# A change to a kernel

A Trainium2 kernel in raw Bass. Each change is traced through the code before it is run; then its result is given, and at the end why.

## The inputs

From the reference program:

~~~python
kernel_name = 'mk_conv_seq_d2_conv_nhwc512_r4_d6e3ec'
~~~

The reference program's inputs, by name, type and shape:

~~~text
x: float32 [8, 32, 32, 128]
L0_conv_ln_scale: float32 [128]
L0_conv_ln_bias: float32 [128]
L0_conv_w_qkv: float32 [128, 384]
L0_conv_b_qkv: float32 [384]
L0_conv_w_out: float32 [128, 128]
L0_conv_b_out: float32 [128]
L1_conv_Win: float32 [128, 128]
L1_conv_b_in: float32 [128]
L1_conv_Wq: float32 [128, 128]
L1_conv_Wk: float32 [128, 128]
L1_conv_Wv: float32 [128, 128]
L1_conv_g1: float32 [128]
L1_conv_be1: float32 [128]
L1_conv_g2: float32 [128]
L1_conv_be2: float32 [128]
L1_conv_Wf1: float32 [128, 256]
L1_conv_bf1: float32 [256]
L1_conv_Wf2: float32 [256, 128]
L1_conv_bf2: float32 [128]
L1_conv_Wout: float32 [128, 128]
L1_conv_bout: float32 [128]
~~~

## The kernel

This version passes the check below. Parts that the changes do not touch are left out, as marked.

~~~python
# ... lines 1 to 5 stand in the diff
T = SIDE * SIDE
TILES = T // P
HALF = 512
HEADS, HD = 8, 16
PAIRS = HEADS // 2
PARTS = 3
ROWS1 = PARTS * 2 * HD
MROW = PARTS * HD
STEPS = PAIRS * TILES
POOL = 4
GRID = SIDE // POOL
POS = GRID * GRID
TOPK = 16
FF = 2 * C
SCALE = HD ** -0.5
SAFE_SQUARES = 60 / SCALE * 2 / 1.02
# ... lines 22 to 61 stand in the diff
    fp32, f32r, bf16, i32 = mybir.dt.float32, mybir.dt.float32r, mybir.dt.bfloat16, mybir.dt.int32
    ALU = mybir.AluOpType
    ACT = mybir.ActivationFunctionType
    AX = mybir.AxisListType
# ... lines 66 to 69 left out
    with ExitStack() as ctx:
        def sb(name, shape, dt=fp32):
            return ctx.enter_context(nc.sbuf_tensor(name, shape, dt))
        def sem(name):
            return ctx.enter_context(nc.semaphore(name))
# ... lines 75 to 77 left out
        wf2_s, wout_s = sb("wf2_s", [P, 2, C]), sb("wout_s", [P, C])
        cols = sb("cols", [P, 12])
        LNS, LNB, BQ, BK, G1, BE1, G2, BE2, BO, BF2 = (cols[:, i:i + 1] for i in (0, 1, 2, 3, 4, 5, 6, 7, 10, 11))
# ... lines 81 to 84 left out
        w2o = sb("w2o", [P, 2, C])
# ... lines 86 to 92 left out
        X, xn = sb("X", [P, TILES, C]), sb("xn", [P, TILES, C])
        xhT, xnT = sb("xhT", [P, T]), sb("xnT", [P, T])
        squares, head_mask_b = sb("squares", [P, 2, T], bf16), sb("head_mask_b", [P, 32], bf16)
        peak, prow, flag = sb("peak", [P, 1]), sb("prow", [1, 256]), sb("flag", [1, 1], i32)
        st0, ln0 = sb("st0", [P, TILES, 6]), [sb(f"ln0_{i}", [P, 8, TILES]) for i in range(2)]
        tokx_new, tokx = sb("tokx_new", [P, TILES, C]), sb("tokx", [P, TILES, C])
# ... lines 99 to 107 left out
        tok, tT, q1T = sb("tok", [P, TILES, C]), sb("tT", [P, T]), sb("q1T", [P, T])
        hT, that = sb("hT", [P, 2, T]), sb("that", [P, TILES, C])
        st1, ln1 = sb("st1", [P, TILES, 6]), sb("ln1", [P, 8, TILES])
# ... lines 111 to 123 left out
        E2T = hT[:, 1, :]
        Qt = q1h[:, 0:HALF].rearrange("p (j q) -> p j q", j=PAIRS)
        tok2T, tok2 = Y[:, :, :].rearrange("p t c -> p (t c)"), E2[:, :, :].rearrange("p (t g) k -> p t (g k)", t=TILES)
        k_ones = Y[0:1, :, :].rearrange("o t c -> o (t c)")
        S = ctx.enter_context(nc.psum_tensor("S", [P, 2, T], fp32))
        O = ctx.enter_context(nc.psum_tensor("O", [P, HALF], fp32))
        A = ctx.enter_context(nc.psum_tensor("A", [P, HALF], fp32))
        BC = [ctx.enter_context(nc.psum_tensor(f"BC{i}", [P, HALF], fp32)) for i in range(2)]
# ... lines 132 to 143 left out
        b_filled = [sem("b_filled"), sem("c_filled")]
        b_drained = [sem("b_drained"), sem("c_drained")]
        ln0_ready, xn_ready, that_ready = sem("ln0_ready"), sem("xn_ready"), sem("that_ready")
        before_done = sem("before_done")
        att_done = sem("att_done")
        after_done = sem("after_done")
# ... lines 150 to 153 left out
        stack_in = [sem(f"stack_in{j}") for j in range(PAIRS)]
# ... lines 155 to 173 left out
        def b_after(n, k):
            return b_turn_of[n, k] + 1
# ... lines 176 to 305 left out
        def _(pool):
# ... lines 307 to 309 left out
            def step(n, ins):
                ins.then_inc(consts, 1)
                pool.wait_ge(consts, n)
# ... lines 313 to 327 left out
            def normalise(n):
                wait(ln0_ready, n + 1)
                if n == 1:
                    wait(first_filled, 2)
                else:
                    wait(a_filled, a_after(n - 1, "xn", 1))
                ln = ln0[n % 2]
                for t in range(TILES):
                    ins = pool.tensor_scalar(xn[:, t, :], X[:, t, :], ln[:, 0, t:t + 1], ln[:, 1, t:t + 1],
                                             ALU.subtract, ALU.mult)
                ins.then_inc(xn_ready, 1)
            def place_v(n, j):
                if n == 0:
                    wait(first_dve, 6)
                else:
                    wait(a_drained, a_after(n, "v", 1))
                    wait(pv_done, STEPS * (n - 1) + TILES * (j + 1))
# ... lines 345 to 347 left out
            def means_share(n):
                wait(fold_added, 3)
                wait(ln0_ready, n + 1)
                if n > 0:
                    wait(tokx_moved, n)
                for t in range(TILES):
                    ins = pool.tensor_scalar(tokx_new[:, t, :], win_sum[:, :], ln0[n % 2][:, 0, t:t + 1], None, ALU.mult)
                ins.then_inc(means_ready, 1)
            def square(n):
                wait(a_drained, a_after(n, "k", 1))
                for i, part in enumerate((qh, kh)):
                    ins = pool.tensor_tensor(squares[:, i, :], part[:, :].bitcast(fp32), part[:, :].bitcast(fp32), ALU.mult)
                ins.then_inc(squares_ready, 1)
            def q1_rest(n):
                for h in range(2):
                    wait(b_drained[h], b_after(n, K_Q1 + h))
# ... lines 364 to 369 left out
            def image(n):
                if n > 0:
                    place_v(n, 3)
                    wait(b_drained[1], b_after(n - 1, K_TOK + 1))
                    wait(a_drained, a_after(n, "tokx", 1))
# ... lines 375 to 395 left out
        def _(pe):
            def b_turn(n, k):
                if b_turn_of[n, k] > 0:
                    pe.wait_ge(b_drained[k % 2], b_turn_of[n, k])
                return BC[k % 2], b_filled[k % 2]
            def b_ready(n, k):
                pe.wait_ge(b_drained[k % 2], b_after(n, k))
            def a_turn(n, use, i):
                if a_turn_of[n, use, i] > 0:
                    pe.wait_ge(a_drained, a_turn_of[n, use, i])
            def sums_of_squares(bank, filled):
                for i in range(2):
                    for h in range(2):
                        r = 32 * (2 * i + h)
                        mm = pe.matmul(bank[r:r + 32, :], head_mask_b[:, :], squares[:, i, h * HALF:(h + 1) * HALF],
# ... lines 411 to 418 stand in the diff
                        mm = pe.transpose(A[:, t * P:(t + 1) * P], xn[:, 4 * h + t, :], ident[:, :])
                    mm.then_inc(a_filled, 1)
                if s in AT_Q + AT_K:
                    c, h = (0, AT_Q.index(s)) if s in AT_Q else (C, AT_K.index(s))
                    a_turn(n, "k" if c else "q", h)
                    pe.matmul(A[:, :], wqkv_s[:, c:c + C], half(xnT, h), start=True, stop=True).then_inc(a_filled, 1)
                if s in AT_V:
                    a_turn(n, "v", AT_V.index(s))
                    by_token(A, a_filled, [(xnT, wqkv_s[:, 2 * C:3 * C])], AT_V.index(s))
                if s in AT_TOKX:
                    a_turn(n, "tokx", AT_TOKX.index(s))
                    by_token(A, a_filled, [(xhT, win_s[:, :])], AT_TOKX.index(s))
                if s == AT_BOUND:
# ... lines 432 to 437 left out
            def row_maxima(n):
                for j in range(PAIRS):
                    pe.wait_ge(stack_in[j], 32 + 16 * STACK_DMAS * (n + 1))
                if n > 0:
                    pe.wait_ge(probs_ready, 2 * STEPS * n)
                pe.sem_inc(pe_passed, 1)
                with pe.Fori(0, TILES) as t:
                    pe.wait_ge(tile_copied, TILES * n + t + 1)
                    for h in range(HEADS):
                        pe.wait_ge(max_drained, MAX_TILES * n + HEADS * t + h + 1)
                        r = 64 * (h % 2)
                        for c in range(2):
                            mm = pe.matmul(S[:, h % 2, c * HALF:(c + 1) * HALF], Qt[r:r + MROW, h // 2, :],
                                           Ks[r:r + MROW, h // 2, c * HALF:(c + 1) * HALF], start=True, stop=True)
                        mm.then_inc(max_filled, 1)
# ... lines 453 to 457 left out
            def scores(n, s, c):
# ... lines 459 to 464 left out
                for a in range(2):
                    head = slice(64 * a, 64 * a + MROW + 1)
                    mm = pe.matmul(S[:, c, a * HALF:(a + 1) * HALF], Ks[head, j, kb * P:(kb + 1) * P],
                                   Qs[head, j, c * HALF:(c + 1) * HALF], start=True, stop=True)
                mm.then_inc(scores_ready, 1)
            def weighted(n, s):
                j, kb = s // TILES, s % TILES
                pe.wait_ge(probs_ready, 2 * STEPS * n + 2 * s + 2)
                if kb == 0:
                    pe.wait_ge(va_ready, PAIRS * n + j + 1)
                    if n > 0 or j > 0:
                        pe.wait_ge(o_turned, PAIRS * n + j)
                for a in range(2):
                    for c in range(2):
                        r = 32 * (2 * a + c)
                        mm = pe.matmul(O[r:r + 32, :], Va[:, kb, 2 * j + a, :], Pr[:, (STEPS * n + s) % 3, c, a * HALF:(a + 1) * HALF],
                                       start=(kb == 0), stop=(kb == TILES - 1))
                mm.then_inc(pv_done, 1)
            def turn4(bank, filled, src, h):
                for t in range(4):
                    mm = pe.transpose(bank[:, t * P:(t + 1) * P], src[:, 4 * h + t, :], ident[:, :])
                mm.then_inc(filled, 1)
            def by_token(bank, filled, pairs, h):
                for t in range(4):
                    c = (4 * h + t) * P
                    for i, (lhs, w) in enumerate(pairs):
                        mm = pe.matmul(bank[:, t * P:(t + 1) * P], lhs[:, c:c + P], w, start=(i == 0),
# ... lines 492 to 512 stand in the diff
                        mm = pe.matmul(bank[0:ROWS1, j * POS:(j + 1) * POS], wk3[:, j, :, :].rearrange("p a b -> p (a b)"),
                                       pooled[:, :], start=True, stop=True)
                    mm.then_inc(filled, 1)
# ... lines 516 to 522 stand in the diff
                        pe.wait_ge(q1_stacked, 16 * STACK1_DMAS * (n + 1))
                    for h in range(2):
# ... lines 525 to 588 stand in the diff
            pe.wait_ge(consts, 2)
            for _ in range(WAKE):
                pe.matmul(FIRST[4][:, 0:P], ident[:, :], ident[:, :], start=True, stop=True)
            for h in range(2):
                pe.wait_ge(xn_ready if h else half_xn, 1)
                turn4(FIRST[6 + h], first_filled, xn, h)
# ... lines 595 to 603 left out
            pe.transpose(BC[0][:, 2 * P:3 * P], wf2_s[:, 1, :], ident[:, :]).then_inc(folded, 1)
# ... lines 605 to 609 left out
            pe.matmul(BC[1][:, 2 * C:3 * C], wT[:, 2, :], wout_s[:, :], start=True, stop=True).then_inc(folded, 1)
# ... lines 611 to 613 left out
            pe.matmul(BC[0][:, 2 * C:3 * C], all_ones[:, :], win_s[:, :], start=True, stop=True).then_inc(folded, 1)
# ... lines 615 to 623 left out
            def image(n):
# ... lines 625 to 631 left out
                for s in range(STEPS):
# ... lines 633 to 637 left out
                    if n > 0:
                        before_tasks(n, STEPS + s)
                    if n + 1 < IMAGES:
                        before_tasks(n + 1, s)
                    if n > 1:
                        after_tasks(n - 2, STEPS + s)
                    if n > 0:
                        after_tasks(n - 1, s)
                weighted(n, STEPS - 2)
                weighted(n, STEPS - 1)
            image(0)
            pe.wait_ge(weights_in, 16 * WEIGHT_DMAS)
            pe.wait_ge(first_dve, FIRST_DVE)
            for n in range(1, IMAGES):
                image(n)
            for s in range(AFTER_END):
                for _ in range(WARM.get(s, 0)):
                    for a in range(2):
                        head = slice(64 * a, 64 * a + MROW + 1)
                        pe.matmul(S[:, 0, a * HALF:(a + 1) * HALF], Ks[head, 0, 0:P], Qs[head, 0, 0:HALF], start=True, stop=True)
                after_tasks(IMAGES - 2, STEPS + s)
                after_tasks(IMAGES - 1, s)
        @block.scalar
        def _(act):
            def drain_b(n, k):
                act.wait_ge(b_filled[k % 2], b_after(n, k))
                return BC[k % 2], b_drained[k % 2]
            def exps(n, s, c):
                g = STEPS * n + s
                act.wait_ge(scores_ready, 2 * g + c + 1)
                if c == 0 and g > 2:
# ... lines 669 to 705 stand in the diff
                        act.activation(hT[:, f, :], hT[:, f, :], ACT.Gelu).then_inc(gelu_ready, 1)
            act.wait_ge(fold_in, 16 * FOLD_DMAS)
# ... lines 708 to 720 left out
            act.activation(wT[:, :, :].rearrange("p a c -> p (a c)"), BC[0][:, 0:3 * P], ACT.Copy).then_inc(fold_copied, 1)
            for i, part in enumerate((qh, kh)):
                if i == 1:
                    act.wait_ge(folded, 2)
                    act.activation(wow[:, :], BC[1][:, 0:C], ACT.Copy)
                    act.activation(w2o[:, :, :].rearrange("p a c -> p (a c)"), BC[1][:, C:3 * C], ACT.Copy).then_inc(fold_copied, 1)
# ... lines 727 to 729 left out
            def image(n):
                for s in range(STEPS):
                    exps(n, s, 0)
                    exps(n, s, 1)
                    if n + 1 < IMAGES:
                        before_tasks(n + 1, s)
                    if n > 1:
                        after_tasks(n - 2, STEPS + s)
                    if n > 0:
                        after_tasks(n - 1, s)
            image(0)
            act.wait_ge(weights_in, 16 * WEIGHT_DMAS)
            for n in range(1, IMAGES):
                image(n)
            for s in range(AFTER_END):
                after_tasks(IMAGES - 2, STEPS + s)
                after_tasks(IMAGES - 1, s)
        @block.vector
        def _(dve):
            def step(own, ins):
                ins.then_inc(own[0], 1)
                own[2] += 1
                dve.wait_ge(own[0], own[1] + own[2])
            def drain_a(n, use, i):
                dve.wait_ge(a_filled, a_after(n, use, i))
# ... lines 755 to 764 stand in the diff
                dve.tensor_tensor(v, v_e, v_o, ALU.add)
                step(own, dve.tensor_tensor(d, m_e, m_o, ALU.subtract))
                dve.tensor_scalar(mean, mean, 0.5, None, ALU.mult)
                dve.tensor_scalar(v, v, 1.0 / C, eps, ALU.mult, ALU.add)
                step(own, dve.scalar_tensor_tensor(out=w, in0=d, scalar=0.25, in1=d, op0=ALU.mult, op1=ALU.mult))
                step(own, dve.tensor_tensor(v, v, w, ALU.add))
                dve.tensor_scalar(w, v, -0.5, None, ALU.mult)
                step(own, dve.tensor_scalar(y.bitcast(i32), v.bitcast(i32), -0.5, RSQRT_MAGIC, ALU.mult, ALU.add))
                for k in range(3):
                    step(own, dve.tensor_tensor(g, y, y, ALU.mult))
                    step(own, dve.tensor_tensor(d, g, w, ALU.mult))
                    ins = dve.scalar_tensor_tensor(out=y, in0=d, scalar=1.5, in1=y, op0=ALU.add, op1=ALU.mult)
                    if k < 2:
                        step(own, ins)
                if deviation:
                    step(own, ins)
                    ins = dve.tensor_tensor(ln[:, 6, :], v, y, ALU.mult)
                ins.then_inc(ready, 1)
            def drain_tokx(bank, ln, h):
                for i in range(4):
                    t = 4 * h + i
                    ins = dve.scalar_tensor_tensor(out=tokx_new[:, t, :], in0=bank[:, i * C:(i + 1) * C],
# ... lines 787 to 796 left out
            def bound(own, row):
# ... lines 798 to 804 left out
            def before_tasks(n, s):
                if s in AT_Q + AT_K:
# ... lines 807 to 810 left out
                    drain_a(n, "k" if s in AT_K else "q", h)
                    drain_qk(own_before, A[:, :], s in AT_K, h).then_inc(a_drained, 1)
                if s in AT_V:
                    dve.wait_ge(va_ready, PAIRS * n)
                    drain_a(n, "v", AT_V.index(s))
                    drain_v(A, AT_V.index(s)).then_inc(a_drained, 1)
                if s in AT_TOKX:
                    h = AT_TOKX.index(s)
                    dve.wait_ge(means_ready, n + 1)
                    drain_a(n, "tokx", h)
                    drain_tokx(A, ln0[n % 2], h).then_inc(a_drained, 1)
                if s == AT_BOUND:
                    drain_a(n, "bound", 0)
                    dve.tensor_reduce(peak[:, :], A[:, :], AX.X, ALU.max).then_inc(a_drained, 1)
                if s == AT_FLAG:
                    dve.wait_ge(mrow_in, 16 * HEADS * n)
                    drain_a(n, "flag", 0)
# ... lines 828 to 834 stand in the diff
                dve.sem_inc(dve_passed, 1)
                with dve.Fori(0, TILES) as t:
                    dve.wait_ge(max_filled, MAX_TILES * n + HEADS * t + 1)
                    for a in range(2):
                        head = slice(64 * a, 64 * a + MROW)
                        ins = dve.tensor_copy(Qt[head, :, :], Qs[head, :, bass.ds(t * P, P)].bitcast(fp32))
                    ins.then_inc(tile_copied, 1)
                    for h in range(HEADS):
                        dve.wait_ge(max_filled, MAX_TILES * n + HEADS * t + h + 2)
                        dve.tensor_reduce(mx[:, bass.ds(h * TILES + t, 1)], S[:, h % 2, :], AX.X, ALU.max)\
# ... lines 845 to 847 left out
            def divide_o(n, j):
                own = own_attention
                if n > 0 or j > 0:
                    dve.wait_ge(on_ready, PAIRS * n + j)
                dve.wait_ge(pv_done, STEPS * n + TILES * (j + 1))
                dve.transpose(OT[:, :, :].rearrange("p q e -> p (q e)"), O[:, :]).then_inc(o_turned, 1)
                dve.wait_ge(o_turned, PAIRS * n + j + 1)
                step(own, dve.reciprocal(rden[:, :].unsqueeze(2), OT[:, :, HD:HD + 1]))
                step(own, dve.tensor_tensor(OT[:, :, 0:HD], OT[:, :, 0:HD], rden[:, :].unsqueeze(2).to_broadcast([P, 16, HD]),
                                            ALU.mult))
# ... lines 858 to 866 stand in the diff
                                            ALU.subtract, ALU.mult)
# ... lines 868 to 882 stand in the diff
                        step(own, dve.tensor_reduce(fields.rearrange("p (y x) -> p y x", x=GRID),
# ... lines 884 to 890 stand in the diff
                        for a in range(2):
                            ins = dve.tensor_scalar(K1s[rows1, :, a, :], part[rows1, :, :].bitcast(fp32),
                                                    pair_mask[rows1, a:a + 1], None, ALU.mult)
                        return ins
# ... lines 895 to 898 left out
                    place(low, k1l).then_inc(drained, 1)
# ... lines 900 to 906 stand in the diff
                        bank, drained = drain_b(n, k)
                        ins = dve.tensor_reduce(r8[:, 2 * j + h:2 * j + h + 1], bank[:, :], AX.X, ALU.max)
                        if k < K_RT - 1:
                            ins.then_inc(drained, 1)
# ... lines 911 to 921 stand in the diff
                    step(own, dve.tensor_tensor(rsel[:, :], rB[:, :], ident[0:POS, 0:POS], ALU.mult))
                    step(own, dve.tensor_reduce(rcol[:, :], rsel[:, :], AX.X, ALU.add))
# ... lines 924 to 926 left out
                    step(own, dve.tensor_tensor(rgt[:, :], rgt[:, :], rsel[:, :], ALU.add))
# ... lines 928 to 934 stand in the diff
                                      mask.to_broadcast([P, HEADS, TOPK]), ALU.mult).then_inc(drained, 1)
                    bank, drained = drain_b(n, K_SELV)
# ... lines 937 to 943 stand in the diff
                        step(own, dve.tensor_reduce(m2[:, G * h:G * h + G], sc, AX.X, ALU.max))
# ... lines 945 to 951 stand in the diff
                        step(own, dve.tensor_reduce(den2[:, g], E2[:, g, :], AX.X, ALU.add))
# ... lines 953 to 972 stand in the diff
            dve.memset(all_ones[:, :], 1.0)
# ... lines 974 to 981 left out
            dve.tensor_copy(iota_f[:, :], iota_i[:, :]).then_inc(vsetup, 1)
# ... lines 983 to 989 stand in the diff
                if t == 3:
                    ins.then_inc(half_xn, 1)
            ins.then_inc(xn_ready, 1)
# ... lines 993 to 1004 left out
            dve.tensor_tensor(tok_bias[:, :], BC[0][:, 0:C], rows[:, 1, :], ALU.add).then_inc(fold_added, 1)
            dve.tensor_tensor(out_bias[:, :], BC[0][:, C:2 * C], rows[:, 2, :], ALU.add).then_inc(fold_added, 1)
            dve.tensor_copy(win_sum[:, :], BC[0][:, 2 * C:3 * C]).then_inc(fold_added, 1)
            dve.wait_ge(first_filled, 9)
            dve.tensor_reduce(peak[:, :], FIRST[4], AX.X, ALU.max).then_inc(first_dve, 1)
            dve.wait_ge(first_filled, 10)
            bound(own, FIRST[5][0:1, 0:P]).then_inc(first_dve, 1)
            assert own[2] == FIRST_STEPS
            dve.wait_ge(means_ready, 1)
            for h in range(2):
                dve.wait_ge(first_filled, 11 + h)
                drain_tokx(BC[h], ln0[0], h).then_inc(first_dve, 1)
            def image(n):
# ... lines 1018 to 1025 left out
                for s in range(STEPS):
# ... lines 1027 to 1030 left out
                    if n + 1 < IMAGES:
                        before_tasks(n + 1, s)
                    if n > 1:
                        after_tasks(n - 2, STEPS + s)
                    if n > 0:
                        after_tasks(n - 1, s)
                    if n == 0 and s == 0:
                        first_norm(1)
                    if s == AT_LN0 and n + 2 < IMAGES:
                        first_norm(n + 2)
                divide_o(n, PAIRS - 1)
            image(0)
            dve.wait_ge(weights_in, 16 * WEIGHT_DMAS)
            for n in range(1, IMAGES):
                image(n)
            for s in range(AFTER_END):
                after_tasks(IMAGES - 2, STEPS + s)
                after_tasks(IMAGES - 1, s)
_INS = ['x', 'L0_conv_ln_scale', 'L0_conv_ln_bias', 'L0_conv_w_qkv', 'L0_conv_b_qkv', 'L0_conv_w_out', 'L0_conv_b_out',
        'L1_conv_Win', 'L1_conv_b_in', 'L1_conv_Wq', 'L1_conv_Wk', 'L1_conv_Wv', 'L1_conv_g1', 'L1_conv_be1',
        'L1_conv_g2', 'L1_conv_be2', 'L1_conv_Wf1', 'L1_conv_bf1', 'L1_conv_Wf2', 'L1_conv_bf2', 'L1_conv_Wout',
        'L1_conv_bout']
_OUTS = [((8, 32, 32, 128), 'float32')]
def kernel(**inputs):
    import numpy as _np
    import concourse.bacc as _bacc
    from concourse import mybir as _mybir
    from concourse.bass_utils import run_bass_kernel_spmd as _run
# ... lines 1059 to 1071 left out
~~~

## The check

Each version is built for the chip and then run in the instruction-level simulator with its race detector on. The run must end, and the outputs must be finite and agree with the reference within bounds. A version can fail by a data race, a semaphore race, a deadlock, NaN or inf, wrong values, a read of memory that it has not written, or a refusal by the build. The simulator fills memory that was never written with NaN and refuses most reads of bytes that still belong to an earlier tile.

## Change 1, to the kernel above

~~~diff
--- before.py
+++ after.py
@@ -1,5 +1,6 @@
 import concourse.bass as bass
 from concourse import mybir
+from collections import namedtuple
 from contextlib import ExitStack
 P = 128
 IMAGES, SIDE, C = 8, 32, 128
@@ -22,40 +23,48 @@
 LN0_EPS, LN1_EPS = 1e-6, 1e-3
 RSQRT_MAGIC = float(0x5F3759DF)
 AT_LN0 = 22
-AT_XN, AT_Q, AT_K, AT_V, AT_TOKX = (10, 12), (15, 17), (19, 21), (23, 31), (32, 33)
+AT_XN, AT_XN_SECOND = (2, 5), (6, 8)
+AT_Q, AT_K, AT_V, AT_TOKX = (15, 17), (19, 21), (23, 25), (29, 33)
 AT_BOUND, AT_FLAG = 26, 28
-AT_TOK, AT_T, AT_Q1, AT_PK, AT_SC, AT_RT, AT_RB = 3, 8, 9, 12, (15, 16, 17, 18), 19, 20
-AT_SEL, AT_S2, AT_E2, AT_PT, AT_TOK2, AT_TT2, AT_T2 = 22, 25, 25, 27, 29, 30, 34
-AT_FF, AT_GELU, AT_OUT = (37, 39), 41, (43, 45)
-AFTER_END = 46
-WARM = {AT_TOK: 4, AT_T: 28, AT_PK: 8, AT_SC[0]: 36, AT_SEL: 8, AT_PT: 16, AT_T2: 22, AT_OUT[0]: 8}
+After = namedtuple("After", "tok norm1 t q1 pk sc rt rb sel s2 exp2 e2 pt tok2 norm2 tt2 t2 ff gelu wout out")
+USUAL = After(tok=3, norm1=8, t=12, q1=13, pk=15, sc=(18, 19, 20, 21), rt=22, rb=23, sel=25, s2=27, exp2=28, e2=28, pt=30,
+              tok2=31, norm2=34, tt2=33, t2=37, ff=(39, 39), gelu=39, wout=40, out=(41, 43))
+ENDING = After(tok=3, norm1=8, t=12, q1=13, pk=14, sc=(17, 18, 19, 20), rt=21, rb=22, sel=23, s2=24, exp2=25, e2=25, pt=27,
+               tok2=28, norm2=30, tt2=29, t2=32, ff=(33, 33), gelu=33, wout=34, out=(35, 36))
+AFTER_END = 44
+def plan(n):
+    return ENDING if n >= IMAGES - 2 else USUAL
+def xn_steps(n):
+    return AT_XN_SECOND if n == 1 else AT_XN
+WARM = {ENDING.tok: 4, ENDING.t: 28, ENDING.pk: 8, ENDING.sc[0]: 36, ENDING.sel: 8, ENDING.pt: 16, ENDING.t2: 22, ENDING.out[0]: 8}
 WAKE = 24
 K_TOK, K_T, K_Q1, K_PK, K_PV, K_SC, K_RT, K_RB, K_SELK, K_SELV = 0, 2, 4, 6, 7, 8, 16, 17, 18, 19
 K_S2, K_PT, K_TOK2, K_TT2, K_T2, K_FF, K_OUT = 20, 22, 24, 26, 28, 30, 34
 FIRST_STEPS = 18
-A_USES = {**{AT_XN[h]: ("xn", h) for h in range(2)}, **{AT_Q[h]: ("q", h) for h in range(2)},
-          **{AT_K[h]: ("k", h) for h in range(2)}, **{AT_V[h]: ("v", h) for h in range(2)},
-          **{AT_TOKX[h]: ("tokx", h) for h in range(2)}, AT_BOUND: ("bound", 0), AT_FLAG: ("flag", 0)}
-B_USES = {AT_TOK: (K_TOK, 2), AT_T: (K_T, 2), AT_Q1: (K_Q1, 2), AT_PK: (K_PK, 2),
-          **{AT_SC[j]: (K_SC + 2 * j, 2) for j in range(PAIRS)}, AT_RT: (K_RT, 1), AT_RB: (K_RB, 1),
-          AT_SEL: (K_SELK, 2), AT_S2: (K_S2, 2), AT_PT: (K_PT, 2), AT_TOK2: (K_TOK2, 2), AT_TT2: (K_TT2, 2),
-          AT_T2: (K_T2, 2), **{AT_FF[f]: (K_FF + 2 * f, 2) for f in range(2)}, **{AT_OUT[h]: (K_OUT + h, 1) for h in range(2)}}
 def a_turns():
     turns = {}
     for g in range(STEPS * (IMAGES + 1)):
         for n in range(1, IMAGES):
-            use = A_USES.get(g - STEPS * (n - 1))
-            if use is not None:
-                turns[n, use[0], use[1]] = len(turns)
+            for use, steps in (("xn", xn_steps(n)), ("q", AT_Q), ("k", AT_K), ("v", AT_V), ("tokx", AT_TOKX),
+                               ("bound", (AT_BOUND,)), ("flag", (AT_FLAG,))):
+                for i, s in enumerate(steps):
+                    if s == g - STEPS * (n - 1):
+                        turns[n, use, i] = len(turns)
     return turns
+def b_uses(at):
+    return ((at.tok, K_TOK, 2), (at.t, K_T, 2), (at.q1, K_Q1, 2), (at.pk, K_PK, 2),
+            *((at.sc[j], K_SC + 2 * j, 2) for j in range(PAIRS)), (at.rt, K_RT, 1), (at.rb, K_RB, 1), (at.sel, K_SELK, 2),
+            (at.s2, K_S2, 2), (at.pt, K_PT, 2), (at.tok2, K_TOK2, 2), (at.tt2, K_TT2, 2), (at.t2, K_T2, 2),
+            *((at.ff[f], K_FF + 2 * f, 2) for f in range(2)), (at.wout, K_OUT, 2))
 def b_turns():
     turns, used = {}, [0, 0]
     for g in range(STEPS * (IMAGES + 3)):
         for n in range(IMAGES):
-            k0, count = B_USES.get(g - STEPS * (n + 1), (0, 0))
-            for k in range(k0, k0 + count):
-                turns[n, k] = used[k % 2]
-                used[k % 2] += 1
+            for s, k0, count in b_uses(plan(n)):
+                if s == g - STEPS * (n + 1):
+                    for k in range(k0, k0 + count):
+                        turns[n, k] = used[k % 2]
+                        used[k % 2] += 1
     return turns
 def two_layers(nc, x, ln_scale, ln_bias, w_qkv, b_qkv, w_out, b_out, Win, b_in, Wq, Wk, Wv, g1, be1, g2, be2,
                Wf1, bf1, Wf2, bf2, Wout, bout, out):
@@ -411,8 +420,8 @@
                                        start=True, stop=True)
                 mm.then_inc(filled, 1)
             def before_tasks(n, s):
-                if s in AT_XN:
-                    h = AT_XN.index(s)
+                if s in xn_steps(n):
+                    h = xn_steps(n).index(s)
                     pe.wait_ge(xn_ready, n + 1)
                     a_turn(n, "xn", h)
                     for t in range(4):
@@ -492,21 +501,22 @@
                                        stop=(i == len(pairs) - 1))
                 mm.then_inc(filled, 1)
             def after_tasks(n, s):
-                if s == AT_TOK:
+                at = plan(n)
+                if s == at.tok:
                     for side in range(2):
                         pe.wait_ge(attn_in[side], 16 * ATTN_DMAS * (PAIRS // 2) * (n + 1))
                     for h in range(2):
                         by_token(*b_turn(n, K_TOK + h), [(attnT, wow[:, :])], h)
-                if s == AT_T:
+                if s == at.t:
                     for h in range(2):
                         pe.wait_ge(that_ready, 4 * n + 1 + h)
                         turn4(*b_turn(n, K_T + h), that, h)
-                if s == AT_Q1:
+                if s == at.q1:
                     for h in range(2):
                         b_ready(n, K_T + h)
                         bank, filled = b_turn(n, K_Q1 + h)
                         pe.matmul(bank[:, :], wq1_s[:, :], half(tT, h), start=True, stop=True).then_inc(filled, 1)
-                if s == AT_PK:
+                if s == at.pk:
                     pe.wait_ge(pooled_ready, 2 * n + 2)
                     bank, filled = b_turn(n, K_PK)
                     for j in range(PAIRS):
@@ -516,7 +526,7 @@
                     bank, filled = b_turn(n, K_PV)
                     pe.matmul(bank[0:POS, 0:2 * C], pooled[:, :], wkv1_s[:, :], start=True, stop=True).then_inc(filled, 1)
                 for j in range(PAIRS):
-                    if s != AT_SC[j]:
+                    if s != at.sc[j]:
                         continue
                     if j == 0:
                         b_ready(n, K_PK)
@@ -525,64 +535,67 @@
                         bank, filled = b_turn(n, K_SC + 2 * j + h)
                         pe.matmul(bank[:, :], K1s[:, j, :, :].rearrange("p a b -> p (a b)"), half(Q1s[0:ROWS1, j, :], h),
                                   start=True, stop=True).then_inc(filled, 1)
-                if s == AT_RT:
+                if s == at.rt:
                     b_ready(n, K_RT - 1)
                     bank, filled = b_turn(n, K_RT)
                     pe.sem_inc(pe_passed, 1)
                     pe.transpose(bank[0:1, 0:P], r1[:, :], ident[:, :]).then_inc(filled, 1)
-                if s == AT_RB:
+                if s == at.rb:
                     b_ready(n, K_RT)
                     bank, filled = b_turn(n, K_RB)
                     pe.matmul(bank[0:POS, 0:POS], ones_row[:, :], red[:, :], start=True, stop=True).then_inc(filled, 1)
-                if s == AT_SEL:
+                if s == at.sel:
                     pe.wait_ge(hot_ready, n + 1)
                     bank, filled = b_turn(n, K_SELK)
                     pe.matmul(bank[:, 0:TOPK], pkv[:, 0:C], hot[:, 0, :], start=True, stop=True).then_inc(filled, 1)
                     bank, filled = b_turn(n, K_SELV)
                     pe.matmul(bank[:, 0:C], hot[:, :, :].rearrange("p a b -> p (a b)"), pkv[:, C:2 * C],
                               start=True, stop=True).then_inc(filled, 1)
-                if s == AT_S2:
+                if s == at.s2:
                     b_ready(n, K_Q1)
                     b_ready(n, K_Q1 + 1)
                     b_ready(n, K_SELK)
                     for h in range(2):
                         by_token(*b_turn(n, K_S2 + h), [(q1T, bd_k[:, :, :].rearrange("p a b -> p (a b)"))], h)
-                if s == AT_PT:
+                if s == at.pt:
                     for h in range(2):
                         pe.wait_ge(e2_ready, 2 * n + 1 + h)
                         turn4(*b_turn(n, K_PT + h), E2[:, :, :].rearrange("p (t h) k -> p t (h k)", t=TILES), h)
-                if s == AT_TOK2:
+                if s == at.tok2:
                     for h in range(2):
                         b_ready(n, K_PT + h)
                         by_token(*b_turn(n, K_TOK2 + h), [(E2T, bd_v[:, :, :].rearrange("p a b -> p (a b)"))], h)
-                if s == AT_TT2:
+                if s == at.tt2:
                     for h in range(2):
                         b_ready(n, K_TOK2 + h)
                         turn4(*b_turn(n, K_TT2 + h), tok2, h)
-                if s == AT_T2:
+                if s == at.t2:
                     for h in range(2):
                         pe.wait_ge(that_ready, 4 * n + 3 + h)
                         turn4(*b_turn(n, K_T2 + h), that, h)
-                if s in AT_FF:
-                    f = AT_FF.index(s)
+                for f in range(2):
+                    if s != at.ff[f]:
+                        continue
                     for h in range(2):
                         b_ready(n, K_T2 + h)
                         bank, filled = b_turn(n, K_FF + 2 * f + h)
                         pe.matmul(bank[:, :], wf1_s[:, f * C:(f + 1) * C], half(tT, h), start=True, stop=True)\
                             .then_inc(filled, 1)
-                if s in AT_OUT:
-                    h = AT_OUT.index(s)
-                    bank, filled = b_turn(n, K_OUT + h)
-                    for t in range(4):
-                        c = (4 * h + t) * P
-                        pe.matmul(bank[:, t * P:(t + 1) * P], tok2T[:, c:c + P], wout_s[:, :], start=(t == 0), stop=False)
+                if s == at.wout:
+                    for h in range(2):
+                        bank, filled = b_turn(n, K_OUT + h)
+                        for t in range(4):
+                            c = (4 * h + t) * P
+                            pe.matmul(bank[:, t * P:(t + 1) * P], tok2T[:, c:c + P], wout_s[:, :], start=(t == 0), stop=False)
+                if s in at.out:
+                    h = at.out.index(s)
                     for f in range(2):
                         pe.wait_ge(gelu_ready, 2 * n + 1 + f)
                         for t in range(4):
                             c = (4 * h + t) * P
-                            mm = pe.matmul(bank[:, t * P:(t + 1) * P], hT[:, f, c:c + P], w2o[:, f, :],
+                            mm = pe.matmul(BC[h][:, t * P:(t + 1) * P], hT[:, f, c:c + P], w2o[:, f, :],
                                            start=False, stop=(t == 3 and f == 1))
-                    mm.then_inc(filled, 1)
+                    mm.then_inc(b_filled[h], 1)
             def by_token_first(bank, lhs, w, h):
                 by_token(bank, first_filled, [(lhs, w)], h)
             pe.sem_inc(max_filled, 1)
@@ -669,37 +682,38 @@
                     act.wait_ge(pv_done, g - 2)
                 act.activation(Pr[:, g % 3, c, :], S[:, c, :], ACT.Exp, scale=SCALE).then_inc(probs_ready, 1)
             def before_tasks(n, s):
-                if s in AT_XN:
-                    h = AT_XN.index(s)
+                if s in xn_steps(n):
+                    h = xn_steps(n).index(s)
                     act.wait_ge(a_filled, a_after(n, "xn", h))
                     act.activation(half(xhT, h), A[:, :], ACT.Copy)
                     act.activation(half(xnT, h), A[:, :], ACT.Identity, bias=LNB, scale=LNS).then_inc(a_drained, 1)
             def after_tasks(n, s):
-                if s in (AT_T, AT_T2):
-                    g, be, k0 = (G1, BE1, K_T) if s == AT_T else (G2, BE2, K_T2)
+                at = plan(n)
+                if s in (at.t, at.t2):
+                    g, be, k0 = (G1, BE1, K_T) if s == at.t else (G2, BE2, K_T2)
                     for h in range(2):
                         bank, drained = drain_b(n, k0 + h)
                         act.activation(half(tT, h), bank[:, :], ACT.Identity, bias=be, scale=g).then_inc(drained, 1)
-                if s == AT_Q1:
+                if s == at.q1:
                     if n > 0:
                         act.wait_ge(q1_stacked, 16 * STACK1_DMAS * n)
                     for h in range(2):
                         bank, drained = drain_b(n, K_Q1 + h)
                         act.activation(half(q1T, h), bank[:, :], ACT.Copy)
                         act.activation(half(q1h, h), bank[:, :], ACT.Copy).then_inc(drained, 1)
-                if s in (AT_PT, AT_TT2):
-                    dst, k0 = {AT_PT: (E2T, K_PT), AT_TT2: (tok2T, K_TT2)}[s]
-                    if s == AT_TT2 and n > 0:
+                if s in (at.pt, at.tt2):
+                    dst, k0 = {at.pt: (E2T, K_PT), at.tt2: (tok2T, K_TT2)}[s]
+                    if s == at.tt2 and n > 0:
                         act.wait_ge(out_done, 2 * 16 * n)
                     for h in range(2):
                         bank, drained = drain_b(n, k0 + h)
                         act.activation(half(dst, h), bank[:, :], ACT.Copy).then_inc(drained, 1)
-                if s == AT_S2:
+                if s == at.exp2:
                     for h in range(2):
                         act.wait_ge(b_drained[h], b_after(n, K_S2 + h))
                         g = slice(TILES * HEADS // 2 * h, TILES * HEADS // 2 * (h + 1))
                         act.activation(E2[:, g, :], E2[:, g, :], ACT.Exp, scale=SCALE).then_inc(e2_exp, 1)
-                if s == AT_GELU:
+                if s == at.gelu:
                     for f in range(2):
                         for h in range(2):
                             act.wait_ge(b_drained[h], b_after(n, K_FF + 2 * f + h))
@@ -755,10 +769,11 @@
             def drain_b(n, k):
                 dve.wait_ge(b_filled[k % 2], b_after(n, k))
                 return BC[k % 2], b_drained[k % 2]
-            def layer_norm(own, src, st, ln, eps, ready, deviation=False):
+            def statistics(src, st):
                 for t in range(TILES):
                     ins = dve.bn_stats(st[:, t, :], src[:, t, :])
-                step(own, ins)
+                return ins
+            def layer_norm(own, st, ln, eps, ready, deviation=False):
                 m_e, v_e, m_o, v_o = (st[:, :, i] for i in (1, 2, 4, 5))
                 mean, y, d, v, w, g = (ln[:, i, :] for i in range(6))
                 dve.tensor_tensor(mean, m_e, m_o, ALU.add)
@@ -828,7 +843,8 @@
                     bound(own_before, A[0:1, 0:P]).then_inc(a_drained, 1)
             def first_norm(n):
                 dve.wait_ge(x_in, 16 * (n + 1))
-                layer_norm(own_before, X, st0, ln0[n % 2], LN0_EPS, ln0_ready, deviation=True)
+                step(own_before, statistics(X, st0))
+                layer_norm(own_before, st0, ln0[n % 2], LN0_EPS, ln0_ready, deviation=True)
             def row_maxima(n):
                 for j in range(PAIRS):
                     dve.wait_ge(stack_in[j], 32 + 16 * STACK_DMAS * (n + 1))
@@ -858,9 +874,10 @@
                 if n > 0 or j >= 2:
                     dve.wait_ge(attn_in[j % 2], 16 * ATTN_DMAS * (PAIRS // 2 * n + j // 2))
                 dve.transpose(On[:, j % 2, :], OT[:, :, :].rearrange("p q e -> p (q e)")).then_inc(on_ready, 1)
-            def normal_form(own, src):
-                layer_norm(own, src, st1, ln1, LN1_EPS, after_done)
-                own[2] += 1
+            def normal_form(own, src, n, k):
+                if n >= 0:
+                    for h in range(2):
+                        dve.wait_ge(b_filled[h], b_after(n, k + h))
                 dve.wait_ge(own[0], own[1] + own[2])
                 for t in range(TILES):
                     ins = dve.tensor_scalar(that[:, t, :], src[:, t, :], ln1[:, 0, t:t + 1], ln1[:, 1, t:t + 1],
@@ -868,15 +885,20 @@
                     if t % 4 == 3:
                         ins.then_inc(that_ready, 1)
             def after_tasks(n, s):
+                at = plan(n)
                 own = own_after
-                if s == AT_TOK:
+                if s == at.tok:
                     dve.wait_ge(tokx_moved, n + 1)
                     for h in range(2):
                         bank, drained = drain_b(n, K_TOK + h)
                         dve.tensor_tensor(flat4(tok, h), bank[:, :], flat4(tokx, h), ALU.add).then_inc(drained, 1)
                         dve.wait_ge(drained, b_after(n, K_TOK + h))
-                    normal_form(own, tok)
-                if s == AT_T:
+                    step(own, statistics(tok, st1))
+                    layer_norm(own, st1, ln1, LN1_EPS, after_done)
+                    own[2] += 1
+                if s == at.norm1:
+                    normal_form(own, tok, n - 1, K_T2)
+                if s == at.t:
                     for h in range(2):
                         dve.wait_ge(b_drained[h], b_after(n, K_T + h))
                         fields = pooled[:, POS // 2 * h:POS // 2 * (h + 1)]
@@ -884,7 +906,7 @@
                                                     half(tT, h).rearrange("p (y a x b) -> p y x a b", y=GRID // 2, a=POOL, x=GRID),
                                                     AX.XY, ALU.add))
                         dve.tensor_scalar(fields, fields, 1.0 / POOL ** 2, None, ALU.mult).then_inc(pooled_ready, 1)
-                if s == AT_PK:
+                if s == at.pk:
                     bank, drained = drain_b(n, K_PK)
                     keys = bank[0:ROWS1, 0:PAIRS * POS].rearrange("p (j k) -> p j k", j=PAIRS)
                     def place(rows1, part):
@@ -900,7 +922,7 @@
                     bank, drained = drain_b(n, K_PV)
                     dve.tensor_copy(pkv[:, :], bank[0:POS, 0:2 * C]).then_inc(drained, 1)
                 for j in range(PAIRS):
-                    if s != AT_SC[j]:
+                    if s != at.sc[j]:
                         continue
                     for h in range(2):
                         k = K_SC + 2 * j + h
@@ -911,11 +933,11 @@
                     if j == PAIRS - 1:
                         step(own, ins)
                         dve.tensor_reduce(r1[:, :], r8[:, :], AX.X, ALU.max).then_inc(b_drained[1], 1)
-                if s == AT_RT:
+                if s == at.rt:
                     bank, drained = drain_b(n, K_RT)
                     step(own, dve.tensor_copy(rrow[:, :], bank[0:1, 0:P]))
                     dve.tensor_tensor(red[:, :], rrow[:, 0:POS], rrow[:, POS:2 * POS], ALU.max).then_inc(drained, 1)
-                if s == AT_RB:
+                if s == at.rb:
                     bank, drained = drain_b(n, K_RB)
                     dve.tensor_copy(rB[:, :], bank[0:POS, 0:POS]).then_inc(drained, 1)
                     dve.wait_ge(drained, b_after(n, K_RB))
@@ -928,7 +950,7 @@
                     step(own, dve.tensor_reduce(rank[:, :], rgt[:, :], AX.X, ALU.add))
                     dve.tensor_scalar(hot[:, :, :], iota_f[:, :].unsqueeze(1).to_broadcast([POS, HEADS, TOPK]),
                                       rank[:, 0:1], None, ALU.is_equal).then_inc(hot_ready, 1)
-                if s == AT_SEL:
+                if s == at.sel:
                     mask = head_mask[:, :].unsqueeze(2)
                     bank, drained = drain_b(n, K_SELK)
                     dve.tensor_tensor(bd_k[:, :, :], bank[:, 0:TOPK].unsqueeze(1).to_broadcast([P, HEADS, TOPK]),
@@ -937,7 +959,7 @@
                     dve.tensor_tensor(bd_v[:, :, :], bank[:, 0:C].rearrange("p (h d) -> p h d", h=HEADS),
                                       mask.to_broadcast([P, HEADS, HD]), ALU.mult).then_inc(drained, 1)
                 G = TILES * HEADS // 2
-                if s == AT_S2:
+                if s == at.s2:
                     for h in range(2):
                         bank, drained = drain_b(n, K_S2 + h)
                         sc = bank[:, :].rearrange("p (g k) -> p g k", k=TOPK)
@@ -945,7 +967,7 @@
                         dve.tensor_tensor(E2[:, G * h:G * h + G, :], sc,
                                           m2[:, G * h:G * h + G].unsqueeze(2).to_broadcast([P, G, TOPK]),
                                           ALU.subtract).then_inc(drained, 1)
-                if s == AT_E2:
+                if s == at.e2:
                     for h in range(2):
                         g = slice(G * h, G * h + G)
                         dve.wait_ge(e2_exp, 2 * n + 1 + h)
@@ -953,20 +975,26 @@
                         step(own, dve.reciprocal(m2[:, g], den2[:, g]))
                         dve.tensor_tensor(E2[:, g, :], E2[:, g, :], m2[:, g].unsqueeze(2).to_broadcast([P, G, TOPK]),
                                           ALU.mult).then_inc(e2_ready, 1)
-                if s == AT_TOK2:
+                if s == at.tok2:
                     for h in range(2):
                         bank, drained = drain_b(n, K_TOK2 + h)
                         dve.tensor_tensor(flat4(tok2, h), bank[:, :], flat4(tok, h), ALU.add).then_inc(drained, 1)
                         dve.wait_ge(drained, b_after(n, K_TOK2 + h))
-                    normal_form(own, tok2)
-                if s in AT_FF:
-                    f = AT_FF.index(s)
+                    step(own, statistics(tok2, st1))
+                if s == at.norm2 - 2:
+                    layer_norm(own, st1, ln1, LN1_EPS, after_done)
+                    own[2] += 1
+                if s == at.norm2:
+                    normal_form(own, tok2, n, K_T)
+                for f in range(2):
+                    if s != at.ff[f]:
+                        continue
                     for h in range(2):
                         bank, drained = drain_b(n, K_FF + 2 * f + h)
                         dve.tensor_scalar(hT[:, f, h * HALF:(h + 1) * HALF], bank[:, :], cols[:, 8 + f:9 + f], None, ALU.add)\
                             .then_inc(drained, 1)
-                if s in AT_OUT:
-                    h = AT_OUT.index(s)
+                if s in at.out:
+                    h = at.out.index(s)
                     bank, drained = drain_b(n, K_OUT + h)
                     dve.tensor_tensor(tiles4(Y, h), bank[:, :].rearrange("p (t c) -> p t c", t=4),
                                       out_bias[:, :].unsqueeze(1).to_broadcast([P, 4, C]), ALU.add).then_inc(drained, 1)
@@ -983,7 +1011,8 @@
             own_before, own_after, own_attention = [before_done, 0, 0], [after_done, 0, 0], [att_done, 0, 0]
             own = [first_steps, 0, 0]
             dve.wait_ge(x_in, 16)
-            layer_norm(own, X, st0, ln0[0], LN0_EPS, ln0_ready, deviation=True)
+            step(own, statistics(X, st0))
+            layer_norm(own, st0, ln0[0], LN0_EPS, ln0_ready, deviation=True)
             dve.wait_ge(ln0_ready, 1)
             for t in range(TILES):
                 ins = dve.tensor_scalar(xn[:, t, :], X[:, t, :], ln0[0][:, 0, t:t + 1], ln0[0][:, 1, t:t + 1], ALU.subtract, ALU.mult)
~~~

### Trace

1. The hunks in order.
 - Imports and schedule: `namedtuple`; `AT_XN` moves to (2, 5), or (6, 8) for image 1; `AT_V` and `AT_TOKX` move. Two tables of after-steps, `USUAL` and `ENDING`, picked by `plan(n)`; `AFTER_END` becomes 44.
 - K_OUT and K_OUT+1 are now both taken at step `wout`.
 - PE: `xn_steps(n)`; all `at.` names. The wout matmuls for both BC banks come at `at.wout`, and the hT matmuls plus the increment of `b_filled[h]` at `at.out[h]`.
 - ACT: the same names; the exp of E2 at `exp2`.
 - DVE: `statistics` is split from `layer_norm` (st, ln); `normal_form` moves to `norm1`/`norm2` with waits on `b_filled`; ff, out and first_norm are renamed.

2. Constants. TILES = 1024/128 = 8, STEPS = 4 * 8 = 32, IMAGES = 8. `plan(n)` gives ENDING for images 6 and 7 and USUAL for 0 to 5. An after-task of image n at step s has g = 32(n+1)+s.

3. Does the A bank's turn order follow the code? For image n the uses stand at 2, 5, 15, 17, 19, 21, 23, 25, 26, 28, 29, 33. The last is step 1 of the next trip, before the next xn at 2. For image 1, xn is at 6, 8, still before q at 15. PE runs `before_tasks(n, STEPS + s)` ahead of `before_tasks(n + 1, s)`. No two A uses share a g, so the order agrees.

4. Does xn at step 2 get its `xn_ready`? The pool's `normalise(n)` waits for `ln0_ready`, which first_norm raises at step 22 of the image two earlier, and for the previous xn transposes. The pool's `image(n)` also waits for `b_after(n - 1, K_TOK + 1)`, a step 3 event. Whether `normalise` is called before or after that wait is in lines 375 to 395, which are left out. This stays open, and nothing is rested on it.

5. Is the new split of the layer norm safe? tok in USUAL: statistics and layer_norm at 3, `normal_form` at 8. tok2: statistics at 31, layer_norm at 34-2 = 32, `normal_form` at 34. The next image's tok is at 3+32 = 35, after 34, so `st1` and `ln1` are free by then. In ENDING tok2 = 28 and norm2-2 = 28: the `at.tok2` block stands above the `at.norm2 - 2` block, so statistics come first. `own[2] += 1` follows the uncounted `ins.then_inc(ready, 1)`, so counts agree with `after_done`.

6. Can `that` be overwritten while PE reads it? norm1 of image n waits for `b_filled` of K_T2 of image n-1 (37, that is step 5, before 8), raised by the transposes that read `that`. norm2 waits for K_T of the same image. `if n >= 0` skips the missing image. Closed by `dve.wait_ge(b_filled[h], b_after(n, k + h))`.

7. Do the other shared buffers hold? Y carries `tok2T`: wout reads it at 40, and DVE writes Y at 41 after `b_filled` of K_OUT. That fill comes from a later PE matmul, and the Trainium skill (TensorE) says matmuls complete in program order. `E2T` is `hT[:, 1, :]`: PE reads it at tok2 (31), and DVE writes hT at 39 after draining a later PE matmul. Closed.

8. B bank turns, USUAL. wout at 40 takes BC[0] and BC[1] for K_OUT = 34 and 35. They stay open until out[0] at 41 and out[1] at 43. In terms of the next image that is steps 8 to 11. The next image uses B at tok = 3, then at t = 12. Nothing asks for either bank while the groups are open. Step 41 and 43 fill, DVE drains, t at 12 (44) takes its turn. Trips 0 to 5 therefore do not block on this.

9. Image 5 (USUAL) followed by image 6 (ENDING): out of image 5 falls at steps 9 and 11 of image 6's after-work; image 6 has tok = 3 and t = 12. No overlap either.

10. Image 6 followed by image 7, both ENDING, in the tail loop. `wout=34, out=(35, 36)` for image 6; `tok=3` for image 7. The tail runs `after_tasks(IMAGES - 2, STEPS + s)` then `after_tasks(IMAGES - 1, s)`.
 - s = 2: image 6 at step 34: both `b_turn(6, K_OUT + h)` and eight wout matmuls.
 - s = 3: image 6 at step 35: `h = at.out.index(35)` = 0; the hT matmuls go to BC[0], and `b_filled[0]` rises. Then image 7 at step 3 is tok.
 - s = 4: image 6 at step 36: out[1] for BC[1].
 Does image 7's tok ask for BC[1] before out[1] has been issued?

11. Turn numbers. Image 6 wout has g = 32*7+34 = 258, so `turns[6, 35] = used[1]`; call it U, and `used[1]` becomes U+1. Image 7 tok has g = 32*8+3 = 259, so K_TOK+1 = 1, odd, gets `turns[7, 1] = U+1`. No B use of either image lies between them: image 6's ff is at 33, and its out takes no turn.

12. The PE line at s = 3 is `by_token(*b_turn(n, K_TOK + h), ...)` for h = 0, 1. For h = 0, `b_turn` waits until `b_drained[0]` has counted K_OUT. PE filled that just before, DVE drains it in its own step 35, and this wait is met. For h = 1, `pe.wait_ge(b_drained[k % 2], b_turn_of[n, k])` waits for `b_drained[1]` >= U+1.

13. Who raises `b_drained[1]` from U to U+1? DVE at step 36: `bank, drained = drain_b(n, K_OUT + h)` with h = 1, which waits for `b_filled[1]` >= `b_after(6, 35)` = U+1. The increment of `b_filled[1]` for that turn is PE's `mm.then_inc(b_filled[h], 1)` at out[1], step 36, s = 4. That lies behind the PE wait at s = 3. The wout matmuls at step 34 carry no increment.

14. Could something else supply the increment? `b_filled[1]` is raised by PE for turns in order, and all earlier turns were counted. ACT's and DVE's other increments of `b_drained[1]` belong to earlier drains, each paired with a fill; U+1 cannot be reached without this one. DVE at its s = 3 also stops in image 7's tok drain on `b_filled[1]`, which PE has not raised. So PE waits for DVE, and DVE waits for PE. No timing alters this.

15. Was this pairing harmless before? In the earlier table out[0] and out[1] each took a turn at 43 and 45, and each was filled within its own step, so no bank was held across steps. The new early wout holds both banks across steps 34 to 36, and only the ENDING table puts another image's tok inside that span.

16. Rest: `at.ff` both at one step (33 or 39) take four turns in the order of `b_uses`; PE fills f = 0 then f = 1, DVE drains f = 0 then f = 1. `exp2` waits for the drained K_S2 banks. AFTER_END 44 covers image 7's last step, 36. New names exist before use. Operands and engines are unchanged in kind.

17. Weighing. The cycle of steps 10 to 14 is certain on every schedule and comes near the end of the run. The pool order in step 4 could block earlier, but its lines are left out, and it too would be a hang. No race or wrong address was found in the printed lines. The forecast is a deadlock: PE waits at image 7's tok for BC[1], which image 6's out[1] still holds.

Verdict before the run: it deadlocks (chance of passing: 3 in 100).

### Result

The version deadlocked.

~~~text
DeadlockException: Deadlock detected!
simulate(): machine quiescent with 54 timeline(s) still parked — deadlock:
  core 0 I-1149: parked on SemWait { wait: SyncWait { sync_type: semaphore, id: 120, ant_name: Some("c_drained"), wait_mode: sem_ge_imm, wait_value: Some(126), wait_reg: None }, receive_overhead_ns: 0 }
  core 0 I-12681: parked on SemWait { wait: SyncWait { sync_type: semaphore, id: 118, ant_name: Some("c_filled"), wait_mode: sem_ge_imm, wait_value: Some(127), wait_reg: None }, receive_overhead_ns: 7 }
  core 0 I-1658: parked on SemWait { wait: SyncWait { sync_type: semaphore, id: 119, ant_name: Some("b_drained"), wait_mode: sem_ge_imm, wait_value: Some(129), wait_reg: None }, receive_overhead_ns: 8 }
[cut]
~~~

## Trying a fix

Step 13 found this cycle. PE's image 7 tok waits for `c_drained` >= 126 (seven images, 18 odd turns each), but the printed line, I-1149, is SP's `store(6)`, which waits for the same count; `c_filled` >= 127 is DVE's; `b_drained` >= 129 is Pool's `q1_rest(7)`. The list is cut. Image 6's out[1] must precede image 7's tok; `ENDING.out` sets that.

~~~diff
--- before.py
+++ after.py
@@ -31,5 +31,5 @@
               tok2=31, norm2=34, tt2=33, t2=37, ff=(39, 39), gelu=39, wout=40, out=(41, 43))
 ENDING = After(tok=3, norm1=8, t=12, q1=13, pk=14, sc=(17, 18, 19, 20), rt=21, rb=22, sel=23, s2=24, exp2=25, e2=25, pt=27,
-               tok2=28, norm2=30, tt2=29, t2=32, ff=(33, 33), gelu=33, wout=34, out=(35, 36))
+               tok2=28, norm2=30, tt2=29, t2=32, ff=(33, 33), gelu=33, wout=34, out=(34, 35))
 AFTER_END = 44
 def plan(n):
~~~

At tail step 3 image 6's step 35 is called before image 7's tok on PE and DVE, so out[1] is filled and drained first. Turn numbers hang on `wout` and stay. At step 34 the wout matmuls precede out[0], and gelu at 33 precedes both, so `Y` is written after its reads. `WARM` gains no clashing key. The remaining risk is a fault in image 7's tail or in left-out lines that the deadlock hid. Chance of passing: 88 in 100.

The patched version passed the check.

The run confirms that the cycle is cured in the simulator; the patched version was not run on a chip. It gives up the step between `wout` and out[0] in `ENDING`. "gelu at 33 precedes both" is false of the wout matmuls: only the hT matmuls wait for `gelu_ready`. Giving `b_drained` >= 129 to `q1_rest(7)` fits the count but is only likely, since a left-out stream may wait for it too.

## Why change 1 failed

The rule, from the code: an in-order stream must issue its own fill or drain of a bank's turn before it waits on that bank's next turn. Before the change each `AT_OUT` turn was taken and filled within one step, so no other use of the bank could fall between. By the code's own waits a chip would hang too; not run.

The trace in hindsight. Steps 10 to 14 decided it, with the right cause. Two slips. Step 1 says that `first_norm` is "renamed"; its name stands, and only its `layer_norm` call is split in two. Step 15 says wout "holds both banks across steps 34 to 36"; BC[0] is filled at 35, and only BC[1] stays open until 36.

Step 4 left a question open that turns on left-out lines, the order inside the pool's `image`. The result settles that doubt for this run: PE reached image 7's tok, so the pool did not block the xn work before it. The reasons in steps 5 to 9 agree with the code; the patched version keeps those parts and moves only the `ENDING` out steps, to 34 and 35.

To carry over. When an accumulation group's first matmuls are moved to an earlier step than the matmul that signals the bank, check for every pair of overlapping images, the tail included, that no other use of that bank falls between the two steps on the same stream.
